# Transformer layer with rotary chunk attention, masked cross scores and routed experts

A Trainium2 kernel in raw Bass, and a series of changes to it. Each change is traced through the code, then its result is given.

The kernel runs four batches of eight attention steps through `batches`: batch 0 and batch 3 are unrolled, and batches 1 and 2 form a `Fori` loop. The tensor engine projects, scores, transposes and weighs into PSUM, the scalar and vector engines evacuate PSUM as high and low halves, and GPSIMD finishes the rotary embedding and the cross scores. The residual, cross-score and router work of batch p runs as `post_dve(p, l)` and its counterparts one batch later, inside the steps of batch p + 1, or after `batches` for batch 3. The PSUM tensor `ot` is shared in time by transposes, attention outputs and router logits, and every hand-over is ordered by explicit semaphore counts. After the batches, tokens are sorted by expert through `scratch`, multiplied segment by segment and scattered to `out`.

## The inputs

The reference program's inputs, by name, type and shape:

~~~text
x: float32 [4, 256, 256]
ctx_512: float32 [4, 256, 64]
mask_SxS2_bk1: bool [256, 256]
mask_BxS2_bf0: bool [4, 256]
L0_attn_wq: float32 [256, 2048]
L0_attn_wk: float32 [256, 512]
L0_attn_wv: float32 [256, 512]
L0_attn_wo: float32 [2048, 256]
L0_xattn_Wq: float32 [64, 64]
L0_xattn_bq: float32 [64]
L0_xattn_Wk: float32 [64, 64]
L0_xattn_bk: float32 [64]
L0_ffn_weight: float32 [256, 256]
L0_ffn_scale: float32 [256]
L0_ffn_expert_masks: float32 [32, 256, 256]
L0_ffn_router_w: float32 [32, 256]
~~~

## The kernel

This version passes the check below. Parts that the changes do not touch are left out, as marked.

~~~python
import concourse.bass as bass
from concourse import mybir
from contextlib import ExitStack
B, S, H = 4, 256, 256
NH, NG, D = 16, 4, 128
HG = NH // NG
CHUNK, NCH, TOPK = 32, 8, 4
E_N = 32
CTX = 64
P = 128
KC = H // P
TT = S // P
NT = B * TT
STEPS = NG * 2
SEGS = NT + E_N - 1
ROW = 264
EPS = 1e-5
SCALE = float(D) ** -0.5
NEG = -1.0e30
NCAND = NCH - 1
USES = {0: ["K", "Q", "V0", "V1"], 1: ["Q"], 2: ["K", "Q"], 3: ["Q"],
        4: ["K", "Q"], 5: ["Q"], 6: ["K", "Q"], 7: ["Q"]}
USE0 = {l: sum(len(USES[m]) for m in range(l)) for l in range(9)}
ROPE0 = {l: sum(u in ("K", "Q") for m in range(l) for u in USES[m]) for l in range(9)}
N_USE, N_ROPE, PRE = USE0[8], ROPE0[8], 3
SLICES = ["K", "Q0", "V", "Q1", "O0", "Q2", "Q3", "O1", "O2", "O3"]
EARLY = 4
LATE = {0: [4, 5], 2: [6, 7], 4: [8], 5: [9]}
RAW_E = 12
def program(nc, x, ctxT, smask, kmask, wq, wk, wv, wo, xwq, xwk, xbias, ffw, ffscale, masks, rw, cosT, sinT, ident, consts, tri, causal, out, scratch):
    fp32, f32r, bf16 = mybir.dt.float32, mybir.dt.float32r, mybir.dt.bfloat16
    u32, i32, u8 = mybir.dt.uint32, mybir.dt.int32, mybir.dt.uint8
    ALU, ACT, AX = mybir.AluOpType, mybir.ActivationFunctionType, mybir.AxisListType
    with ExitStack() as ctx:
        def sb(name, shape, dt=fp32):
            return ctx.enter_context(nc.sbuf_tensor(name, shape, dt))
        def pb(name, shape, dt=fp32):
            return ctx.enter_context(nc.psum_tensor(name, shape, dt))
        sems = {}
        def sem(name):
            sems[name] = ctx.enter_context(nc.semaphore(name))
            return sems[name]
# ... lines 43 to 97 left out
        def sorted_T(kc):
            return (qt if kc == 0 else swap)[:, :, :, :].rearrange("p a b c -> p (a b c)")
# ... lines 100 to 107 left out
        token = con[:, 160:168]
        mx = [small[:, 4 * i:4 * i + 4] for i in range(2)]
        nm = [small[:, 8 + 4 * i:12 + 4 * i] for i in range(2)]
        sums = [small[:, 16 + 4 * i:20 + 4 * i] for i in range(2)]
        rsum = [small[:, 24 + 4 * i:28 + 4 * i] for i in range(2)]
        gate = small[:, 32:46].rearrange("p (h n) -> p h n", h=2)
        rank = small[:, 48:62].rearrange("p (h n) -> p h n", h=2)
        selb = small[:, 64:80].rearrange("p (h n) -> p h n", h=2)
        bn = small[:, 80:92].rearrange("p (t s) -> p t s", t=2)
        mv = small[:, 92:96].rearrange("p (t s) -> p t s", t=2)
        rstd = small[:, 96:98]
        bn2 = small[:, 100:112].rearrange("p (t s) -> p t s", t=2)
        mv2 = small[:, 112:116].rearrange("p (t s) -> p t s", t=2)
        rstd2 = small[:, 116:118]
        xmx, xnm, xsum, xrs = (small[:, 120 + 2 * i:122 + 2 * i] for i in range(4))
        xany = small[:, 128:130]
        logit = small[:, 136:200].rearrange("p (t e) -> p t e", t=2)
        lnm, lsum = small[:, 200:202], small[:, 202:204]
        cmp = small[:, 208:208 + 196].rearrange("p (a m) -> p a m", m=2 * NCAND)
        cmp_gt = cmp[:, :, 0:NCAND].rearrange("p (h n) m -> p h n m", h=2)
        cmp_eq = cmp[:, :, NCAND:].rearrange("p (h n) m -> p h n m", h=2)
        eidx = small[:, 404:406]
        proj = pb("proj", [P, 2, 512])
        sc = pb("sc", [P, 4, 512])
        ot = pb("ot", [P, 512])
        y = pb("y", [P, TT, H])
        ld_x, ld_w, ld_c, ld_m = sem("ld_x"), [sem(f"ld_w{i}") for i in range(len(SLICES))], sem("ld_c"), sem("ld_m")
        w_hi_ok, w_lo_ok = sem("w_hi_ok"), sem("w_lo_ok")
        xnr_ok, xt_full, xt_hi_ok, xt_lo_ok = sem("xnr_ok"), sem("xt_full"), sem("xt_hi_ok"), sem("xt_lo_ok")
        pj_full, pj_act, pj_dve = sem("pj_full"), sem("pj_act"), sem("pj_dve")
        pool_t2, rope_ok, km_ok = sem("pool_t2"), sem("rope_ok"), sem("km_ok")
        sc_full, nm_ok, exp_ok, pn_ok = sem("sc_full"), sem("nm_ok"), sem("exp_ok"), sem("pn_ok")
        pt_full, pt_hi_ok, pt_lo_ok = sem("pt_full"), sem("pt_hi_ok"), sem("pt_lo_ok")
        pv_full, ot_hi_ok, ot_lo_ok, o_done = sem("pv_full"), sem("ot_hi_ok"), sem("ot_lo_ok"), sem("o_done")
        d_sm, d_nm, d_ln, d_post = sem("d_sm"), sem("d_nm"), sem("d_ln"), sem("d_post")
        x1_ok, qc_ok, xm_ok, xs_ok = sem("x1_ok"), sem("qc_ok"), sem("xm_ok"), sem("xs_ok")
        xnm_ok, xexp_ok, xn3_ok, x3_full, x3_ok = sem("xnm_ok"), sem("xexp_ok"), sem("xn3_ok"), sem("x3_full"), sem("x3_ok")
        lg_m, lg_x = sem("lg_m"), sem("lg_x")
        lg_full, lg_ok, lnm_ok, lexp_ok, row_ok = sem("lg_full"), sem("lg_ok"), sem("lnm_ok"), sem("lexp_ok"), sem("row_ok")
        ld_x2 = sem("ld_x2")
        mb_ok, pace = sem("mb_ok"), sem("pace")
        rs_add, rs2_add = sem("rs_add"), sem("rs2_add")
        mv_ok, rs_ok, mv2_ok, rs2_ok = sem("mv_ok"), sem("rs_ok"), sem("mv2_ok"), sem("rs2_ok")
        p_bias, p_w = sem("p_bias"), sem("p_w")
        su_pe, su_act, su_dve, su_pool = sem("su_pe"), sem("su_act"), sem("su_dve"), sem("su_pool")
        tl = {n: sem("tl_" + n) for n in ("oh", "pe", "dve", "slot", "scat", "back", "xn", "xt", "xte", "reg", "seg", "stage", "acc", "out")}
        def use(b, l, name):
            return PRE + N_USE * b + USE0[l] + USES[l].index(name)
        def bank(l, name):
            return (PRE + USE0[l] + USES[l].index(name)) % 2
        def rope(b, l, name):
            return PRE + N_ROPE * b + ROPE0[l] + (0 if name == "K" or l % 2 else 1)
        def need(eng, s, n):
            if not isinstance(n, int) or n > 0:
                eng.wait_ge(s, n)
        def batches(eng, body):
            body(0, True, False)
            with eng.Fori(1, B - 1) as b:
                body(b, False, False)
            body(B - 1, False, True)
        def w(name, part):
            t = w_hi if part == 0 else w_lo
            return t[:, SLICES.index(name), :]
        PARTS = ((0, 0), (0, 1), (1, 0))
        def segments(eng, body):
            for k in range(3):
                body(k, k)
            with eng.Fori(3, SEGS, 3) as j:
                for k in range(3):
                    body(j + k, k)
        block = ctx.enter_context(nc.Block())
        @block.sync
        def _(sp):
            xr = x.rearrange("b (t p) n -> p (b t) n", p=P)
            wsrc = {"K": wk, "V": wv}
            wsrc.update({f"Q{g}": wq[:, g * 1024:(g + 1) * 1024] for g in range(NG)})
            wsrc.update({f"O{g}": wo[:, g * 1024:(g + 1) * 1024] for g in range(NG)})
            def load_w(i):
                sp.dma_start(raw[SLICES[i]], wsrc[SLICES[i]]).then_inc(ld_w[i], 16)
            sp.dma_start(rows[:, 0:TT, 0:H], xr[:, 0:TT]).then_inc(ld_x, 16)
            load_w(0)
            load_w(1)
            for i in range(2, len(SLICES)):
                load_w(i)
                if i == 3:
                    sp.dma_start(rows[:, TT:NT, 0:H], xr[:, TT:NT]).then_inc(ld_x2, 16)
            for i in range(8):
                if 4 * i == RAW_E:
                    sp.wait_ge(w_lo_ok, len(SLICES))
                    sp.wait_ge(w_hi_ok, len(SLICES))
                if i == 2:
                    sp.wait_ge(su_pe, 8)
                if i % 2 == 0 and i > 0:
                    sp.wait_ge(ld_m, 16 * i)
                sp.dma_start(experts[:, 4 * i:4 * i + 4].rearrange("p e k o -> p (e k o)"),
                             masks[:, 4 * i * KC * H:4 * (i + 1) * KC * H]).then_inc(ld_m, 16)
            sp.wait_ge(tl["scat"], 16 * NT)
            sp.dma_start(xscore[:, :, :], scratch.rearrange("(i p) n -> p i n", p=P)).then_inc(tl["back"], 16)
        @block.gpsimd
        def _(pool):
# ... lines 208 to 212 left out
            def inverse_std(mv_, rstd_, s_in, n, s_out, s_add):
                pool.wait_ge(s_in, n)
                nc.gpsimd.tensor_tensor(rstd_, mv_[:, :, 1], eps2, ALU.add).then_inc(s_add, 1)
                pool.wait_ge(s_add, n)
                nc.gpsimd.tensor_tensor(rstd_, rstd_, neg_half2, ALU.pow).then_inc(s_out, 1)
            def rotate(i, r, n_, width, dst, free_sem, free_n):
                sw = swap[:, i % 2, 0:width, :]
                pool.wait_ge(pj_act, n_ + 1)
                nc.gpsimd.tensor_tensor(sw, sw, sin_sb[:, :].unsqueeze(1).to_broadcast([P, width, S]), ALU.mult).then_inc(pool_t2, 1)
                pool.wait_ge(pj_dve, n_ + 1)
                pool.wait_ge(pool_t2, r + 1)
                nc.gpsimd.tensor_tensor(dst, dst, sw, ALU.add).then_inc(rope_ok, 1)
# ... lines 225 to 229 left out
            def body(b, first, last):
                for l in range(STEPS):
# ... lines 232 to 247 left out
                    e_ap = experts[:, bass.ds(b * STEPS + l, 1), :, :].rearrange("p a k o -> p (a k o)")
                    nc.gpsimd.tensor_tensor(e_ap, e_ap, tern_flat, ALU.mult).then_inc(p_w, 1)
                    if l == 3 and not last:
                        inverse_std(mv, rstd, mv_ok, b + 2, rs_ok, rs_add)
# ... lines 252 to 255 left out
            def cross_scores(p):
                pool.wait_ge(qc_ok, p + 1)
                if isinstance(p, int) and p == 0:
                    pool.wait_ge(su_dve, 6)
                nc.gpsimd.tensor_tensor(post[:, :, :], post[:, :, :], xscore[:, bass.ds(TT * p, TT), 0:S], ALU.mult).then_inc(xs_ok, 1)
                pool.wait_ge(xs_ok, 2 * p + 1)
                pool.wait_ge(mb_ok, 2 * p + 2)
                nc.gpsimd.tensor_tensor(post[:, :, :], post[:, :, :], bias_x[:, :, :], ALU.add).then_inc(xs_ok, 1)
            batches(pool, body)
            inverse_std(mv2, rstd2, mv2_ok, 2 * B - 1, rs2_ok, rs2_add)
# ... lines 266 to 269 left out
            for i in range(NT):
                if i == 0:
                    pool.wait_ge(tl["slot"], 1)
                nc.gpsimd.indirect_dma_start(scratch, bass.IndirectOffsetOnAxis(slot_u[:, i:i + 1], 0),
                                             rows[:, i, :], None).then_inc(tl["scat"], 16)
            pool.wait_ge(tl["acc"], SEGS)
            pool.wait_ge(tl["dve"], 30)
            for i in range(NT):
                nc.gpsimd.indirect_dma_start(out, bass.IndirectOffsetOnAxis(tok_u[:, i:i + 1], 0),
                                             xscore[:, i, 0:H], None).then_inc(tl["out"], 16)
            pool.wait_ge(tl["out"], 16 * NT)
        @block.scalar
        def _(act):
# ... lines 283 to 290 left out
            def split_hi(i):
                act.wait_ge(ld_w[i], 16)
                nc.scalar.activation(w_hi[:, i, :], raw[SLICES[i]], ACT.Copy).then_inc(w_hi_ok, 1)
            def copy_ot(dst, s_):
                nc.scalar.activation(dst, ot[:, :], ACT.Copy).then_inc(s_, 1)
            def halves(i, r, n_, bk, width):
                act.wait_ge(pj_full, n_ + 1)
                need(act, rope_ok, r - 1)
                src = proj[:, bk, 0:width * S].rearrange("p (h s) -> p h s", h=width)
                nc.scalar.activation(swap[0:64, i % 2, 0:width, :], src[64:128], ACT.Copy)
                nc.scalar.activation(swap[64:128, i % 2, 0:width, :], src[0:64], ACT.Copy).then_inc(pj_act, 1)
            for i in range(4):
                act.wait_ge(su_pe, i + 1)
# ... lines 304 to 314 left out
            def pt_hi(v):
                act.wait_ge(pt_full, v + 1)
                need(act, pv_full, v)
                q = (v if isinstance(v, int) else None)
                return q
            def body(b, first, last):
                for l in range(STEPS):
# ... lines 322 to 330 left out
                    def swaps():
                        if not (last and l >= 6):
                            for name in USES[l]:
                                if name in ("K", "Q"):
                                    i = PRE + ROPE0[l] + (0 if name == "K" or l % 2 else 1)
                                    halves(i, rope(b, l, name), use(b, l, name), bank(l, name), 1 if name == "K" else 2)
# ... lines 337 to 353 left out
                    if l == 0:
                        for i, name in enumerate(("V0", "V1")):
                            act.wait_ge(pj_full, use(b, 0, name) + 1)
                            nc.scalar.activation(v_hi[:, i, :], proj[:, bank(0, name), :], ACT.Copy).then_inc(pj_act, 1)
                    if first:
                        for i in LATE.get(l, ()):
# ... lines 360 to 362 left out
            def post_act(p, l):
# ... lines 364 to 372 left out
                if l == 7:
                    act.wait_ge(lnm_ok, p + 1)
                    for t in range(TT):
                        i = nc.scalar.activation(logit[:, t, :], logit[:, t, :], ACT.Exp, bias=lnm[:, t:t + 1],
# ... lines 377 to 379 left out
            V = B * STEPS
# ... lines 381 to 394 left out
            def stage(j, k):
                tile_col = act.value_load(seg_i[0:1, 0, bass.ds(j, 1)], min_val=0, max_val=(NT - 1) * P)
                if k is not None:
                    need(act, tl["seg"], j - 2)
                for kc in range(KC):
                    i = nc.scalar.activation(stage_x[:, k, kc, :], sorted_T(kc)[:, bass.ds(tile_col, P)], ACT.Copy)
                i.then_inc(tl["stage"], 1)
            segments(act, stage)
        @block.vector
        def _(dve):
            def tt(out_, a, b_, op):
                return nc.vector.tensor_tensor(out_, a, b_, op)
            def carrier():
                dve.sem_inc(pace, 1)
            class Chain:
                def __init__(self, s, per):
                    self.s, self.per, self.base, self.n = s, per, 0, 0
                def at(self, base):
                    self.base, self.n = base, 0
                def __call__(self, ins, carry=False):
                    self.n += 1
                    ins.then_inc(self.s, 1)
                    dve.wait_ge(self.s, self.base + self.n)
                    if carry:
                        carrier()
            def split_lo(i):
                dve.wait_ge(w_hi_ok, i + 1)
                nc.vector.tensor_tensor(w_lo[:, i, :], raw[SLICES[i]], w_hi[:, i, :].bitcast(fp32), ALU.subtract).then_inc(w_lo_ok, 1)
            def row_stats(chain, src, bn_, mv_, done):
                carrier()
                for t in range(TT):
                    i = nc.vector.bn_stats(bn_[:, t, :], src[:, t, :])
                chain(i, carry=True)
                for t in range(TT):
                    i = nc.vector.bn_aggr(mv_[:, t, :], bn_[:, t, :])
                i.then_inc(done, 1)
            def row_apply(src, dst, mv_, rstd_, done):
                for t in range(TT):
                    i = nc.vector.tensor_scalar(dst[:, t, :], src[:, t, :], mv_[:, t, 0:1], rstd_[:, t:t + 1], ALU.subtract, ALU.mult)
                i.then_inc(done, 1)
            LN_N = 1
            ln = Chain(d_ln, LN_N)
            def norm_stats(b):
                ln.at(b * LN_N)
                if isinstance(b, int) and b == 0:
                    dve.wait_ge(ld_x, 16)
                else:
                    dve.wait_ge(ld_x2, 16)
                row_stats(ln, rows[:, bass.ds(TT * b, TT), 0:H], bn, mv, mv_ok)
            def norm_apply(b):
                need(dve, xt_full, b)
                dve.wait_ge(rs_ok, b + 1)
                row_apply(rows[:, bass.ds(TT * b, TT), 0:H], xnrow, mv, rstd, xnr_ok)
            def xt_lo():
                return nc.vector.tensor_tensor(xnT_lo[:, :, :].rearrange("p k s -> p (k s)"), ot[:, :],
                                               xnT_hi[:, :, :].rearrange("p k s -> p (k s)").bitcast(fp32), ALU.subtract).then_inc(xt_lo_ok, 1)
            def times_cos(n_, bk, width, dst):
                dve.wait_ge(pj_act, n_ + 1)
                tt(dst, proj[:, bk, 0:width * S].rearrange("p (h s) -> p h s", h=width),
                   cos_sb[:, :].unsqueeze(1).to_broadcast([P, width, S]), ALU.mult).then_inc(pj_dve, 1)
            def chunk_sums(g, u, r):
                dve.wait_ge(rope_ok, r + 1)
                nc.vector.tensor_reduce(kt[:, g % 2, S:S + NCH], kt[:, g % 2, 0:S].rearrange("p (n c) -> p n c", c=CHUNK),
                                        AX.X, ALU.add).then_inc(km_ok, 1)
            norm_stats(0)
            nc.vector.memset(small[:, 64:80], 0.0).then_inc(su_dve, 1)
            dve.sem_inc(lg_ok, 1)
            norm_apply(0)
            dve.wait_ge(su_pool, 64)
            for i in range(2):
                split_lo(i)
            dve.wait_ge(xt_full, 1)
            dve.wait_ge(xt_hi_ok, 1)
            xt_lo()
            for i in range(2, 3):
                split_lo(i)
# ... lines 471 to 478 left out
            nc.vector.tensor_copy(cau_bf[:, :], cau_f[:, :]).then_inc(su_dve, 1)
            nc.vector.tensor_scalar(tern_flat, tern_flat, 2.0, 1.0, ALU.mult, ALU.min).then_inc(d_nm, 1)
            dve.wait_ge(d_nm, 1)
            nc.vector.tensor_scalar(tern_flat, tern_flat, -1.0, 12582912.0, ALU.max, ALU.add).then_inc(d_nm, 1)
            dve.wait_ge(d_nm, 2)
            nc.vector.tensor_scalar(tern_flat, tern_flat, 12582912.0, None, ALU.subtract).then_inc(su_dve, 1)
            dve.wait_ge(su_dve, 3)
            tt(tern[:, :, :], tern[:, :, :], fs_sb[:, :].unsqueeze(1).to_broadcast([P, KC, H]), ALU.mult).then_inc(su_dve, 1)
            for i in range(2):
                dve.wait_ge(su_pe, 6 + 2 * i)
                nc.vector.tensor_scalar(xscore[:, 4 * i:4 * i + 4, 0:S], sc[:, 2 * i:2 * i + 2, :].rearrange("p a (t n) -> p (a t) n", t=2), CTX ** -0.5, None, ALU.mult).then_inc(su_dve, 1)
            SM_N, NM_N = 5, 2
            sm, nrm = Chain(d_sm, SM_N), Chain(d_nm, NM_N)
            def softmax_max(v, l):
# ... lines 493 to 513 left out
                dve.wait_ge(d_nm, 2 + NM_N * v + 1)
                nc.vector.tensor_scalar(nm[q], mx[q], -SCALE, None, ALU.mult).then_inc(nm_ok, 1)
            def normalise(v, l):
                q = l % 2
                dve.wait_ge(exp_ok, v + 1)
                nc.vector.reciprocal(rsum[q], sums[q]).then_inc(d_nm, 1)
                dve.wait_ge(d_nm, 2 + NM_N * v + 2)
                for h in range(2):
                    nc.vector.tensor_scalar(probs[:, h, 0:P], probs[:, h, 0:P], rsum[q][:, h:h + 1], None, ALU.mult)
                    i = nc.vector.tensor_scalar(probs[:, h, P:384], probs[:, h, P:384], rsum[q][:, 2 + h:3 + h], None, ALU.mult)
                i.then_inc(pn_ok, 1)
            def pt_lo(v1, q):
                dve.wait_ge(pt_hi_ok, v1 + 1)
                tt(pT_lo[:, :, :], sc[:, 2 * q:2 * q + 2, 0:384], pT_hi[:, :, :].bitcast(fp32), ALU.subtract).then_inc(pt_lo_ok, 1)
            def ot_lo(v1):
                dve.wait_ge(ot_hi_ok, v1 + 1)
                tt(oT_lo[:, :, :].rearrange("p k s -> p (k s)"), ot[:, :], oT_hi[:, :, :].rearrange("p k s -> p (k s)").bitcast(fp32),
                   ALU.subtract).then_inc(ot_lo_ok, 1)
            def body(b, first, last):
                for l in range(STEPS):
# ... lines 534 to 537 left out
                    def cosines():
                        if not (last and l >= 6):
                            for name in USES[l]:
                                if name == "K":
                                    g = (l // 2 + 1) % NG
                                    times_cos(use(b, l, name), bank(l, name), 1, kt[:, g % 2:g % 2 + 1, 0:S])
                                if name == "Q":
                                    times_cos(use(b, l, name), bank(l, name), 2, qt[:, l % 2])
# ... lines 546 to 555 left out
                    if l == 0:
                        for i, name in enumerate(("V0", "V1")):
                            dve.wait_ge(pj_act, use(b, 0, name) + 1)
                            tt(v_lo[:, i, :], proj[:, bank(0, name), :], v_hi[:, i, :].bitcast(fp32), ALU.subtract).then_inc(pj_dve, 1)
                    if "K" in USES[l] and not (last and l >= 6):
                        chunk_sums((l // 2 + 1) % NG, 4 * b + l // 2 + 1, rope(b, l, "K"))
                    if first:
                        for i in LATE.get(l, ()):
                            split_lo(i)
                    if l == 3 and not last:
                        norm_stats(b + 1)
                    if l == 4 and not last:
                        norm_apply(b + 1)
                    if not first:
                        post_dve(b - 1, l)
            POST_N = 8
            pc = Chain(d_post, POST_N)
            def post_dve(p, l):
                base = p * POST_N
                r2 = rows[:, bass.ds(TT * p, TT), 0:H]
                if l == 1:
                    dve.wait_ge(o_done, STEPS * (p + 1))
                    tt(r2, r2, y[:, :, :], ALU.add).then_inc(x1_ok, 1)
                    pc.at(base)
                    dve.wait_ge(x1_ok, p + 1)
                    row_stats(pc, r2, bn2, mv2, mv2_ok)
                if l == 0:
                    if isinstance(p, int) and p == 0 or not isinstance(p, int):
                        dve.wait_ge(p_bias, 32)
                    tt(bias_x[:, :, :], smask_sb[:, :, :], kmask_sb[:, bass.ds(p, 1), :].to_broadcast([P, TT, S]), ALU.max).then_inc(mb_ok, 1)
                    dve.wait_ge(mb_ok, 2 * p + 1)
                    nc.vector.tensor_scalar(bias_x[:, :, :], bias_x[:, :, :], NEG, None, ALU.mult).then_inc(mb_ok, 1)
                if l == 2:
                    dve.wait_ge(rs2_ok, 2 * p + 1)
                    row_apply(r2, post, mv2, rstd2, qc_ok)
                if l == 3:
                    dve.wait_ge(xs_ok, 2 * p + 2)
                    pc.at(base + 1)
                    pc(nc.vector.tensor_reduce(xmx, post[:, :, :], AX.X, ALU.max))
                    nc.vector.tensor_scalar(xnm, xmx, -1.0, None, ALU.mult).then_inc(xnm_ok, 1)
                if l == 4:
                    dve.wait_ge(xexp_ok, p + 1)
                    pc.at(base + 2)
                    pc(nc.vector.tensor_scalar(xany, xmx, NEG / 2, None, ALU.is_gt))
                    pc(tt(xsum, xsum, xany, ALU.mult))
                    pc(nc.vector.reciprocal(xrs, xsum))
                    pc(tt(xrs, xrs, xany, ALU.mult))
                    for t in range(TT):
                        i = nc.vector.scalar_tensor_tensor(rows[:, bass.ds(TT * p + t, 1), 0:H].rearrange("p a n -> p (a n)"), post[:, t, :], xrs[:, t:t + 1],
                                                           rows[:, bass.ds(TT * p + t, 1), 0:H].rearrange("p a n -> p (a n)"), ALU.mult, ALU.add)
                    i.then_inc(xm_ok, 1)
                    dve.wait_ge(xm_ok, p + 1)
                    row_stats(pc, r2, bn2, mv2, mv2_ok)
                if l == 5:
                    dve.wait_ge(rs2_ok, 2 * p + 2)
                    row_apply(r2, post, mv2, rstd2, xn3_ok)
                if l == 7:
                    dve.wait_ge(lg_full, p + 1)
                    nc.vector.tensor_copy(logit, ot[:, 0:TT * E_N].rearrange("p (t e) -> p t e", t=TT)).then_inc(lg_ok, 1)
                    dve.wait_ge(lg_ok, p + 2)
                    carrier()
                    for t in range(TT):
                        nc.vector.max(lg8x[:, t, :], logit[:, t, :]).then_inc(lg_m, 1)
                    dve.wait_ge(lg_m, 2 * p + 2)
                    nc.vector.tensor_scalar(lnm, lg8x[:, :, 0], -1.0, None, ALU.mult).then_inc(d_post, 1)
                    dve.wait_ge(d_post, base + 8)
                    carrier()
                    for t in range(TT):
                        nc.vector.max_index(idxx[:, t, :], lg8x[:, t, :], logit[:, t, :]).then_inc(lg_x, 1)
                    dve.wait_ge(lg_x, 2 * p + 2)
                    dve.wait_ge(d_post, base + 8)
                    nc.vector.tensor_scalar(rows[:, bass.ds(TT * p, TT), 256:257].rearrange("p t a -> p (t a)"), idxx[:, :, 0],
                                            float(E_N - 1), None, ALU.min).then_inc(lnm_ok, 1)
                    nc.vector.tensor_copy(rows[:, bass.ds(TT * p, TT), 259:260].rearrange("p t a -> p (t a)"), mv2[:, :, 0])
                    nc.vector.tensor_copy(rows[:, bass.ds(TT * p, TT), 260:261].rearrange("p t a -> p (t a)"), rstd2)
                    dve.wait_ge(lexp_ok, p + 1)
                    nc.vector.reciprocal(rows[:, bass.ds(TT * p, TT), 257:258].rearrange("p t a -> p (t a)"), lsum).then_inc(row_ok, 1)
            batches(dve, body)
            V = B * STEPS
            pt_lo(V - 1, 1)
            ot_lo(V - 1)
            for l in range(STEPS):
                post_dve(B - 1, l)
            tc = Chain(tl["dve"], 0)
            dve.wait_ge(row_ok, B)
            tc(nc.vector.tensor_copy(rows[:, :, 258], token))
            tc(nc.vector.memset(rows[:, :, 261:264], 0.0))
            tc(nc.vector.memset(zero256, 0.0))
            oh3 = oh.rearrange("p (i e) -> p i e", i=NT)
# ... lines 645 to 672 left out
            nc.vector.tensor_copy(seg_i[:, 1, 0:SEGS], exp_f)
            tc(nc.vector.scalar_tensor_tensor(seg_f[:, :], tile_f, float(E_N), exp_f, ALU.mult, ALU.add))
            tc(nc.vector.tensor_copy(seg_i[:, 3, 0:SEGS], seg_f[:, :]))
            nc.vector.nop().then_inc(tl["reg"], 1)
            xns = xnrow
            for i in range(NT):
                dve.wait_ge(tl["back"], 16)
                need(dve, tl["xt"], i - 1)
                nc.vector.tensor_scalar(xns[:, i % 2, :], xscore[:, i, 0:H], xscore[:, i, 259:260], xscore[:, i, 260:261],
                                        ALU.subtract, ALU.mult).then_inc(tl["xn"], 1)
            m3 = mask_w.rearrange("p (i e) -> p i e", i=NT)
            tc(tt(m3, xscore[:, :, 256].unsqueeze(2).to_broadcast([P, NT, E_N]), iota_e.unsqueeze(1).to_broadcast([P, NT, E_N]), ALU.is_equal))
            tc(tt(m3, m3, xscore[:, :, 257].unsqueeze(2).to_broadcast([P, NT, E_N]), ALU.mult))
            tc(nc.vector.tensor_copy(tok_u[:, :], xscore[:, :, 258]))
            while tc.n < 30:
                tc(nc.vector.memset(small[:, 500:501], 0.0))
            xs_flat = xscore[:, :, :].rearrange("p i n -> p (i n)")
            def accumulate(j, k):
                row_col = dve.value_load(seg_i[0:1, 2, bass.ds(j, 1)], min_val=0, max_val=(NT - 1) * ROW)
                m_col = dve.value_load(seg_i[0:1, 3, bass.ds(j, 1)], min_val=0, max_val=NT * E_N - 1)
                dve.wait_ge(tl["seg"], j + 1)
                need(dve, tl["acc"], j)
                acc = xs_flat[:, bass.ds(row_col, H)]
                nc.vector.scalar_tensor_tensor(acc, sc[:, k, 0:H], mask_w[:, bass.ds(m_col, 1)], acc, ALU.mult, ALU.add).then_inc(tl["acc"], 1)
            segments(dve, accumulate)
        @block.tensor
        def _(pe):
# ... lines 700 to 706 left out
            def transposes(src):
                for t in range(TT):
                    for kc in range(KC):
                        i = nc.tensor.transpose(ot[:, kc * S + t * P:kc * S + (t + 1) * P], src[:, t, kc * P:(kc + 1) * P], id_sb[:, :])
                return i
            transposes(xnrow).then_inc(xt_full, 1)
            pe.wait_ge(su_act, 4)
            for i in range(NT):
# ... lines 715 to 717 left out
                if i % 2:
                    xs.then_inc(su_pe, 1)
            def project(name, b, l, n_, bk, g):
                need(pe, pj_act, n_ - 1)
                need(pe, pj_dve, n_ - 1)
# ... lines 723 to 734 left out
                else:
                    t = int(name[1])
                    for n, (a, c) in enumerate(PARTS):
                        for kc in range(KC):
                            i = mm(proj[:, bk, :], (xnT_hi if c == 0 else xnT_lo)[:, kc, t * P:(t + 1) * P],
                                   w("V", a)[:, kc * 512:(kc + 1) * 512], start=(n + kc == 0), stop=(n == 2 and kc == KC - 1))
                i.then_inc(pj_full, 1)
            def scores(v, l, u):
                q, g = l % 2, l // 2
                r = 2 + v if isinstance(v, int) and v < 2 else None
                need(pe, pt_hi_ok, v - 1)
                need(pe, pt_lo_ok, v - 1)
                for h in range(2):
                    bk = sc[:, 2 * q + h, :]
                    mm(bk[:, 0:P], qt[:, q, h, 0:P], kt[:, g % 2, 0:P], start=True, stop=False)
                    mm(bk[:, 0:P], id_bf[:, :], cau_bf[:, :], start=False, stop=True)
                    mm(bk[:, P:P + S + NCH], qt[:, q, h, P:S], kt[:, g % 2, :], start=True, stop=False)
                    i = mm(bk[:, S:S + P], id_bf[:, :], cau_bf[:, :], start=False, stop=True)
                i.then_inc(sc_full, 1)
            def transpose_probs(v, q):
                pe.wait_ge(pn_ok, v + 1)
                for h in range(2):
                    for n in range(3):
                        i = nc.tensor.transpose(sc[:, 2 * q + h, n * P:(n + 1) * P], probs[:, h, n * P:(n + 1) * P], id_sb[:, :])
                i.then_inc(pt_full, 1)
            def weigh(v, g):
                pe.wait_ge(pt_lo_ok, v + 1)
                pe.wait_ge(pt_hi_ok, v + 1)
                need(pe, ot_hi_ok, v)
                need(pe, ot_lo_ok, v)
                for h in range(2):
                    for n, (a, c) in enumerate(PARTS):
                        vv, pp = (v_hi, v_lo)[a], (pT_hi, pT_lo)[c]
                        mm(ot[:, h * S:(h + 1) * S], vv[:, 0, g * D:(g + 1) * D], pp[:, h, 0:S], start=(n == 0), stop=False)
                        i = mm(ot[:, h * S + P:(h + 1) * S], vv[:, 1, g * D:(g + 1) * D], pp[:, h, S:384], start=False, stop=(n == 2))
                i.then_inc(pv_full, 1)
            def output(v, l):
                pe.wait_ge(ot_hi_ok, v + 1)
                pe.wait_ge(ot_lo_ok, v + 1)
                for h in range(2):
                    hh = 2 * (l % 2) + h
                    for t in range(TT):
                        for n, (a, c) in enumerate(PARTS):
                            i = mm(y[:, t, :], (oT_hi, oT_lo)[a][:, h, t * P:(t + 1) * P], w(f"O{l // 2}", c)[:, hh * H:(hh + 1) * H],
                                   start=(l == 0 and h == 0 and t == 0 and n == 0), stop=(l == 7 and h == 1 and n == 2), skip_group_check=True)
                i.then_inc(o_done, 1)
# ... lines 781 to 785 left out
            def body(b, first, last):
                for l in range(STEPS):
                    v = b * STEPS + l
                    def projections():
                        if last and l >= 6:
                            return
                        for name in USES[l]:
                            if name[0] == "V":
                                continue
                            g = ((l + 2) // 2) % NG
                            if first:
                                pe.wait_ge(w_lo_ok, SLICES.index(f"Q{g}") + 1)
                            project(name, b, l, use(b, l, name), bank(l, name), g)
                    if first and l < 2:
                        pe.wait_ge(rope_ok, 2 + l)
                    else:
                        lv = (l - 2) % STEPS
                        pe.wait_ge(rope_ok, rope(b if l >= 2 else b - 1, lv, "Q") + 1)
                    pe.wait_ge(km_ok, NG * b + l // 2 + 1)
                    if first and l == 0:
# ... lines 806 to 816 left out
                    if not (first and l < 2):
                        if first and l % 2 == 0:
                            pe.wait_ge(w_lo_ok, SLICES.index(f"O{(l - 2) // 2}") + 1)
                        if l == 2:
                            need(pe, x1_ok, b)
                        output(v - 2, (l - 2) % STEPS)
                    if not (first and l == 0):
                        if l == 6 and not last:
                            pe.wait_ge(xt_hi_ok, b + 2)
                            pe.wait_ge(xt_lo_ok, b + 2)
                        if not first and l == 7:
                            pe.wait_ge(x3_ok, b)
                        if not first and l == 0 and not (isinstance(b, int) and b == 1):
                            pe.wait_ge(lg_ok, b)
                        if first and l == 1:
                            pass
                        if l == 1:
                            pe.wait_ge(pj_dve, use(b, 0, "V1") + 1)
                            pe.wait_ge(pj_act, use(b, 0, "V1") + 1)
                        weigh(v - 1, ((l - 1) % STEPS) // 2)
                    if l == 6:
                        if not last:
                            pe.wait_ge(xt_hi_ok, b + 2)
# ... lines 840 to 850 left out
            def post_pe(p, l, v):
# ... lines 852 to 856 left out
                if l == 7:
                    pe.wait_ge(x3_ok, p + 1)
                    pe.wait_ge(ot_hi_ok, v)
                    pe.wait_ge(ot_lo_ok, v)
                    for t in range(TT):
                        for kc in range(KC):
                            i = mm(ot[:, t * E_N:(t + 1) * E_N], post[:, kc, t * P:(t + 1) * P], rw_sb[:, kc, :], start=(kc == 0), stop=(kc == KC - 1))
                    i.then_inc(lg_full, 1)
            batches(pe, body)
            V = B * STEPS
            transpose_probs(V - 1, 1)
            output(V - 2, 6)
            pe.wait_ge(lg_ok, B)
            weigh(V - 1, NG - 1)
            output(V - 1, 7)
            for l in range(STEPS):
                post_pe(B - 1, l, V)
            pe.wait_ge(tl["oh"], 1)
            pe.wait_ge(p_bias, 48)
            mm(proj[:, 0, 0:256], tri_sb[:, 0, :], oh, start=True, stop=True).then_inc(tl["pe"], 1)
            mm(proj[:, 1, 0:256], tri_sb[:, 1, :], oh, start=True, stop=True).then_inc(tl["pe"], 1)
            for i in range(NT):
                pe.wait_ge(tl["xn"], i + 1)
                need(pe, tl["xte"], i - 3)
                for kc in range(KC):
                    t_ = nc.tensor.transpose(sc[:, i % 4, kc * P:(kc + 1) * P], xnrow[:, i % 2, kc * P:(kc + 1) * P], id_sb[:, :])
                t_.then_inc(tl["xt"], 1)
            pe.wait_ge(tl["xte"], NT)
            pe.wait_ge(tl["reg"], 1)
            pe.wait_ge(p_w, E_N)
            def segment(j, k):
                ex = pe.value_load(seg_i[0:1, 1, bass.ds(j, 1)], min_val=0, max_val=E_N - 1)
                pe.wait_ge(tl["stage"], j + 1)
                need(pe, tl["acc"], j - 2)
                for kc in range(KC):
                    i = mm(sc[:, k, 0:H], stage_x[:, k, kc, :], experts[:, bass.ds(ex, 1), kc, :].rearrange("p a n -> p (a n)"),
                           start=(kc == 0), stop=(kc == KC - 1))
                i.then_inc(tl["seg"], 1)
            segments(pe, segment)
def kernel(x, ctx_512, mask_SxS2_bk1, mask_BxS2_bf0, L0_attn_wq, L0_attn_wk, L0_attn_wv, L0_attn_wo, L0_xattn_Wq,
           L0_xattn_bq, L0_xattn_Wk, L0_xattn_bk, L0_ffn_weight, L0_ffn_scale, L0_ffn_expert_masks, L0_ffn_router_w):
    import numpy as np
    import concourse.bacc as bacc
    from concourse.bass_utils import run_bass_kernel_spmd
    def lay(a):
        return np.ascontiguousarray(a)
    def bits(a):
        return lay(a)
    inv = (1.0 / np.float32(10000.0) ** (np.arange(0, D, 2, dtype=np.float32) / np.float32(D))).astype(np.float32)
    ang = (np.arange(S, dtype=np.float32)[:, None] * inv[None, :]).astype(np.float32)
    cos, sin = np.cos(ang).astype(np.float32).T, np.sin(ang).astype(np.float32).T
    p_, f_ = np.arange(P)[:, None], np.arange(P)[None, :]
    con = np.zeros((P, 256), np.float32)
    past = np.arange(NCAND)[None, :] < (P // CHUNK + p_ // CHUNK)
    con[:, 0:7] = np.where(past, 0.0, NEG)
    con[:, 8:15] = np.where(past, NEG, 0.0)
    n_ = np.arange(NCAND)
    con[:, 16:65] = (n_[None, :] < n_[:, None]).astype(np.float32).reshape(1, -1)
    con[:, 72:104] = np.arange(E_N)
    con[:, 104:104 + SEGS] = np.arange(SEGS)
    con[:, 144:151] = P * np.arange(1, NT)
    con[:, 152:159] = np.arange(1, NT)
    con[:, 176:178], con[:, 178:180] = EPS, -0.5
    con[:, 160:168] = P * np.arange(NT)[None, :] + p_
    tri = np.stack([(p_ < f_) * 1.0, np.ones((P, P))], 1).astype(np.float32)
    def by_slices(a, cols):
        return lay(a.reshape(KC, P, -1, cols).transpose(1, 2, 0, 3).reshape(P, -1))
# ... lines 924 to 948 left out
    for name, a in arrays.items():
        feeds[f"in_{name}_dram"] = a
        args.append(nc.dram_tensor(f"in_{name}_dram", a.shape, mybir.dt.from_np(a.dtype), kind="ExternalInput").ap())
    out = nc.dram_tensor("out_0_dram", (B * S, H), mybir.dt.float32, kind="ExternalOutput").ap()
    scratch = nc.dram_tensor("scratch_rows", (B * S, ROW), mybir.dt.float32, kind="Internal").ap()
# ... lines 954 to 957 left out
~~~

## The check

Each version is built for the chip and then run in the instruction-level simulator with its race detector on. The run must end, and the outputs must be finite and agree with the reference within bounds. A version can fail by a data race (a PSUM bank conflict among them), a semaphore race, a deadlock, NaN or inf, wrong values, a read of memory that it has not written, or a refusal by the build. The simulator fills memory that was never written with NaN and refuses most reads of bytes that still belong to an earlier tile.

## Change 1, to the kernel above

~~~diff
--- before.py
+++ after.py
@@ -827,7 +827,7 @@
                         if not first and l == 7:
                             pe.wait_ge(x3_ok, b)
                         if not first and l == 0 and not (isinstance(b, int) and b == 1):
-                            pe.wait_ge(lg_ok, b)
+                            pe.wait_ge(lg_ok, b - 1)
                         if first and l == 1:
                             pass
                         if l == 1:
@@ -866,7 +866,7 @@
             V = B * STEPS
             transpose_probs(V - 1, 1)
             output(V - 2, 6)
-            pe.wait_ge(lg_ok, B)
+            pe.wait_ge(lg_ok, B - 1)
             weigh(V - 1, NG - 1)
             output(V - 1, 7)
             for l in range(STEPS):
~~~

The change lowers by one the `lg_ok` count that the tensor engine waits for before `weigh`, at step 0 of later batches and in the last `weigh(V - 1, NG - 1)`. Two things are to be checked: whether the copy of `ot` into `logit` is complete before `weigh` in the batch body overwrites `ot`, and whether the same order holds for the `weigh` after `batches`.

During batch b - 1, `post_dve(p, l)` runs with p = b - 2, so step 7 there copies the logits of p from `ot` into `logit`. The setup `dve.sem_inc(lg_ok, 1)` plus p + 1 copies make the count p + 2 = b. The new threshold b - 1 is one short: at b = 2 the setup increment alone meets it. `weigh(v - 1, ...)` with v = 8b also waits `pe.wait_ge(pt_lo_ok, v + 1)`, which is 8b here. Exactly one split, `pt_lo(V - 1, 1)`, is left after `batches(dve, body)`, so splits lag one step and slot 8b - 1 is split in batch b, behind the copy. Before that, `dve.wait_ge(lg_ok, p + 2)` holds the vector queue until the copy's own increment, which the Trainium skill's page "PSUM — Partial Sum Buffer" says fires on completion. The order holds.

For the last `weigh`, `lg_ok` of 3 proves only copies 0 and 1. Its `pt_lo_ok` threshold is 32, met only by the call after `batches`, which follows `post_dve(2, 7)` and its wait for 4. Copy 2 has read `ot`.

Verdict: it passes the check.

Result: the version passed the check.

## Change 2, on top of change 1

~~~diff
--- before.py
+++ after.py
@@ -458,7 +458,6 @@
                                         AX.X, ALU.add).then_inc(km_ok, 1)
             norm_stats(0)
             nc.vector.memset(small[:, 64:80], 0.0).then_inc(su_dve, 1)
-            dve.sem_inc(lg_ok, 1)
             norm_apply(0)
             dve.wait_ge(su_pool, 64)
             for i in range(2):
@@ -582,6 +581,7 @@
                 if l == 0:
                     if isinstance(p, int) and p == 0 or not isinstance(p, int):
                         dve.wait_ge(p_bias, 32)
+                    need(dve, xs_ok, 2 * p)
                     tt(bias_x[:, :, :], smask_sb[:, :, :], kmask_sb[:, bass.ds(p, 1), :].to_broadcast([P, TT, S]), ALU.max).then_inc(mb_ok, 1)
                     dve.wait_ge(mb_ok, 2 * p + 1)
                     nc.vector.tensor_scalar(bias_x[:, :, :], bias_x[:, :, :], NEG, None, ALU.mult).then_inc(mb_ok, 1)
@@ -612,7 +612,7 @@
                 if l == 7:
                     dve.wait_ge(lg_full, p + 1)
                     nc.vector.tensor_copy(logit, ot[:, 0:TT * E_N].rearrange("p (t e) -> p t e", t=TT)).then_inc(lg_ok, 1)
-                    dve.wait_ge(lg_ok, p + 2)
+                    dve.wait_ge(lg_ok, p + 1)
                     carrier()
                     for t in range(TT):
                         nc.vector.max(lg8x[:, t, :], logit[:, t, :]).then_inc(lg_m, 1)
@@ -684,6 +684,7 @@
             tc(tt(m3, xscore[:, :, 256].unsqueeze(2).to_broadcast([P, NT, E_N]), iota_e.unsqueeze(1).to_broadcast([P, NT, E_N]), ALU.is_equal))
             tc(tt(m3, m3, xscore[:, :, 257].unsqueeze(2).to_broadcast([P, NT, E_N]), ALU.mult))
             tc(nc.vector.tensor_copy(tok_u[:, :], xscore[:, :, 258]))
+            print("tail links", tc.n)
             while tc.n < 30:
                 tc(nc.vector.memset(small[:, 500:501], 0.0))
             xs_flat = xscore[:, :, :].rearrange("p i n -> p (i n)")
~~~

The change removes the initial increment of `lg_ok`, lowers the vector engine's wait on it to `p + 1`, adds a wait on `xs_ok` before `bias_x` is rewritten, and prints `tc.n`. Two things are to be checked: whether every remaining `lg_ok` threshold matches the new count, and whether `xs_ok` reaches `2 * p` without `cross_scores` depending on the `bias_x` write that waits for it.

With the setup increment gone, `lg_ok` rises only at the copy in `post_dve(p, 7)`, so it stands at p + 1 after copy p. `dve.wait_ge(lg_ok, p + 1)` therefore needs this batch's own copy before `nc.vector.max` reads `logit`. On the tensor engine, step 0 of batch b must follow the copy of p = b - 2, whose count is b - 1, the threshold in the version it starts from: 1 at b = 2 and 2 at b = 3. At b = 1 it is 0, and no logits precede it. The last `weigh` waits for B - 1 = 3, which is copies 0, 1 and 2. Every threshold fits.

`cross_scores` adds two to `xs_ok` per call, so 2p means calls 0 to p - 1. Call p - 1 waits for `qc_ok` of p and `mb_ok` of 2p, both produced by `post_dve(p - 1, ...)` at steps 2 and 0, ahead of the guarded write. Step 3 of that same pass already waited for `xs_ok` of 2p. The new wait arrives satisfied, and `print` emits no instruction.

Verdict: it passes the check.

Result: the version passed the check.

## Change 3, to the kernel above

~~~diff
--- before.py
+++ after.py
@@ -577,11 +577,13 @@
                     dve.wait_ge(o_done, STEPS * (p + 1))
                     tt(r2, r2, y[:, :, :], ALU.add).then_inc(x1_ok, 1)
                     pc.at(base)
+                    need(dve, row_ok, p)
                     dve.wait_ge(x1_ok, p + 1)
                     row_stats(pc, r2, bn2, mv2, mv2_ok)
                 if l == 0:
                     if isinstance(p, int) and p == 0 or not isinstance(p, int):
                         dve.wait_ge(p_bias, 32)
+                    need(dve, xs_ok, 2 * p)
                     tt(bias_x[:, :, :], smask_sb[:, :, :], kmask_sb[:, bass.ds(p, 1), :].to_broadcast([P, TT, S]), ALU.max).then_inc(mb_ok, 1)
                     dve.wait_ge(mb_ok, 2 * p + 1)
                     nc.vector.tensor_scalar(bias_x[:, :, :], bias_x[:, :, :], NEG, None, ALU.mult).then_inc(mb_ok, 1)
@@ -866,7 +868,7 @@
             V = B * STEPS
             transpose_probs(V - 1, 1)
             output(V - 2, 6)
-            pe.wait_ge(lg_ok, B)
+            pe.wait_ge(lg_ok, B - 1)
             weigh(V - 1, NG - 1)
             output(V - 1, 7)
             for l in range(STEPS):
~~~

The change adds vector-engine waits on `row_ok` before `row_stats` and on `xs_ok` before `bias_x` is rewritten, and lowers the final `lg_ok` wait to `B - 1`. Two things are to be checked: whether both added waits are always satisfied by work that does not itself wait on them, and whether the last `weigh` writes `ot` only after the preceding copy into `logit` has read it.

`row_ok` gains one at the reciprocal that ends `post_dve(p, 7)`. The wait in `post_dve(p, 1)` asks for p, which is the reciprocals of passes 0 to p - 1; all stand earlier in the vector program, and none lies behind this wait. At p = 3 in the tail the three needed come from batches 1, 2 and 3. `xs_ok` gains two per `cross_scores`, and 2p asks for calls 0 to p - 1. `post_dve(p - 1, 3)` already waits `dve.wait_ge(xs_ok, 2 * p + 2)`, which is 2p for that pass. Both added waits close no circle.

The setup increment is still present, so copies 0, 1 and 2 bring `lg_ok` to 4, and B - 1 = 3 leaves copy 2 unproven by that line. `weigh(V - 1, NG - 1)` then waits for `pt_lo_ok` of 32. The 32nd increment comes from `pt_lo(V - 1, 1)` after `batches(dve, body)`. Ahead of it, `post_dve(2, 7)` executes `dve.wait_ge(lg_ok, p + 2)`, which is 4 and needs copy 2 complete. `ot` is read before `weigh` writes it.

Verdict: it passes the check.

Result: the version passed the check.

## Change 4, on top of change 2

~~~diff
--- before.py
+++ after.py
@@ -120,7 +120,7 @@
         mv2 = small[:, 112:116].rearrange("p (t s) -> p t s", t=2)
         rstd2 = small[:, 116:118]
         xmx, xnm, xsum, xrs = (small[:, 120 + 2 * i:122 + 2 * i] for i in range(4))
-        xany = small[:, 128:130]
+        lg8 = small[:, 128:136]
         logit = small[:, 136:200].rearrange("p (t e) -> p t e", t=2)
         lnm, lsum = small[:, 200:202], small[:, 202:204]
         cmp = small[:, 208:208 + 196].rearrange("p (a m) -> p a m", m=2 * NCAND)
@@ -144,7 +144,6 @@
         xnm_ok, xexp_ok, xn3_ok, x3_full, x3_ok = sem("xnm_ok"), sem("xexp_ok"), sem("xn3_ok"), sem("x3_full"), sem("x3_ok")
         lg_m, lg_x = sem("lg_m"), sem("lg_x")
         lg_full, lg_ok, lnm_ok, lexp_ok, row_ok = sem("lg_full"), sem("lg_ok"), sem("lnm_ok"), sem("lexp_ok"), sem("row_ok")
-        ld_x2 = sem("ld_x2")
         mb_ok, pace = sem("mb_ok"), sem("pace")
         rs_add, rs2_add = sem("rs_add"), sem("rs2_add")
         mv_ok, rs_ok, mv2_ok, rs2_ok = sem("mv_ok"), sem("rs_ok"), sem("mv2_ok"), sem("rs2_ok")
@@ -190,7 +189,7 @@
             for i in range(2, len(SLICES)):
                 load_w(i)
                 if i == 3:
-                    sp.dma_start(rows[:, TT:NT, 0:H], xr[:, TT:NT]).then_inc(ld_x2, 16)
+                    sp.dma_start(rows[:, TT:NT, 0:H], xr[:, TT:NT]).then_inc(ld_x, 16)
             for i in range(8):
                 if 4 * i == RAW_E:
                     sp.wait_ge(w_lo_ok, len(SLICES))
@@ -436,10 +435,7 @@
             ln = Chain(d_ln, LN_N)
             def norm_stats(b):
                 ln.at(b * LN_N)
-                if isinstance(b, int) and b == 0:
-                    dve.wait_ge(ld_x, 16)
-                else:
-                    dve.wait_ge(ld_x2, 16)
+                dve.wait_ge(ld_x, 16 if isinstance(b, int) and b == 0 else 32)
                 row_stats(ln, rows[:, bass.ds(TT * b, TT), 0:H], bn, mv, mv_ok)
             def norm_apply(b):
                 need(dve, xt_full, b)
@@ -449,7 +445,7 @@
                 return nc.vector.tensor_tensor(xnT_lo[:, :, :].rearrange("p k s -> p (k s)"), ot[:, :],
                                                xnT_hi[:, :, :].rearrange("p k s -> p (k s)").bitcast(fp32), ALU.subtract).then_inc(xt_lo_ok, 1)
             def times_cos(n_, bk, width, dst):
-                dve.wait_ge(pj_act, n_ + 1)
+                dve.wait_ge(pj_full, n_ + 1)
                 tt(dst, proj[:, bk, 0:width * S].rearrange("p (h s) -> p h s", h=width),
                    cos_sb[:, :].unsqueeze(1).to_broadcast([P, width, S]), ALU.mult).then_inc(pj_dve, 1)
             def chunk_sums(g, u, r):
@@ -567,7 +563,7 @@
                         norm_apply(b + 1)
                     if not first:
                         post_dve(b - 1, l)
-            POST_N = 8
+            POST_N = 5
             pc = Chain(d_post, POST_N)
             def post_dve(p, l):
                 base = p * POST_N
@@ -576,6 +572,7 @@
                     dve.wait_ge(o_done, STEPS * (p + 1))
                     tt(r2, r2, y[:, :, :], ALU.add).then_inc(x1_ok, 1)
                     pc.at(base)
+                    need(dve, row_ok, p)
                     dve.wait_ge(x1_ok, p + 1)
                     row_stats(pc, r2, bn2, mv2, mv2_ok)
                 if l == 0:
@@ -584,7 +581,7 @@
                     need(dve, xs_ok, 2 * p)
                     tt(bias_x[:, :, :], smask_sb[:, :, :], kmask_sb[:, bass.ds(p, 1), :].to_broadcast([P, TT, S]), ALU.max).then_inc(mb_ok, 1)
                     dve.wait_ge(mb_ok, 2 * p + 1)
-                    nc.vector.tensor_scalar(bias_x[:, :, :], bias_x[:, :, :], NEG, None, ALU.mult).then_inc(mb_ok, 1)
+                    nc.vector.tensor_scalar(bias_x[:, :, :], bias_x[:, :, :], -3.0e38, 10.0, ALU.mult, ALU.mult).then_inc(mb_ok, 1)
                 if l == 2:
                     dve.wait_ge(rs2_ok, 2 * p + 1)
                     row_apply(r2, post, mv2, rstd2, qc_ok)
@@ -596,10 +593,7 @@
                 if l == 4:
                     dve.wait_ge(xexp_ok, p + 1)
                     pc.at(base + 2)
-                    pc(nc.vector.tensor_scalar(xany, xmx, NEG / 2, None, ALU.is_gt))
-                    pc(tt(xsum, xsum, xany, ALU.mult))
                     pc(nc.vector.reciprocal(xrs, xsum))
-                    pc(tt(xrs, xrs, xany, ALU.mult))
                     for t in range(TT):
                         i = nc.vector.scalar_tensor_tensor(rows[:, bass.ds(TT * p + t, 1), 0:H].rearrange("p a n -> p (a n)"), post[:, t, :], xrs[:, t:t + 1],
                                                            rows[:, bass.ds(TT * p + t, 1), 0:H].rearrange("p a n -> p (a n)"), ALU.mult, ALU.add)
@@ -618,14 +612,13 @@
                         nc.vector.max(lg8x[:, t, :], logit[:, t, :]).then_inc(lg_m, 1)
                     dve.wait_ge(lg_m, 2 * p + 2)
                     nc.vector.tensor_scalar(lnm, lg8x[:, :, 0], -1.0, None, ALU.mult).then_inc(d_post, 1)
-                    dve.wait_ge(d_post, base + 8)
+                    dve.wait_ge(d_post, base + 5)
                     carrier()
                     for t in range(TT):
                         nc.vector.max_index(idxx[:, t, :], lg8x[:, t, :], logit[:, t, :]).then_inc(lg_x, 1)
                     dve.wait_ge(lg_x, 2 * p + 2)
-                    dve.wait_ge(d_post, base + 8)
-                    nc.vector.tensor_scalar(rows[:, bass.ds(TT * p, TT), 256:257].rearrange("p t a -> p (t a)"), idxx[:, :, 0],
-                                            float(E_N - 1), None, ALU.min).then_inc(lnm_ok, 1)
+                    dve.wait_ge(d_post, base + 5)
+                    nc.vector.tensor_copy(rows[:, bass.ds(TT * p, TT), 256:257].rearrange("p t a -> p (t a)"), idxx[:, :, 0]).then_inc(lnm_ok, 1)
                     nc.vector.tensor_copy(rows[:, bass.ds(TT * p, TT), 259:260].rearrange("p t a -> p (t a)"), mv2[:, :, 0])
                     nc.vector.tensor_copy(rows[:, bass.ds(TT * p, TT), 260:261].rearrange("p t a -> p (t a)"), rstd2)
                     dve.wait_ge(lexp_ok, p + 1)
@@ -902,7 +895,7 @@
     def lay(a):
         return np.ascontiguousarray(a)
     def bits(a):
-        return lay(a)
+        return lay(a).view(np.uint8)
     inv = (1.0 / np.float32(10000.0) ** (np.arange(0, D, 2, dtype=np.float32) / np.float32(D))).astype(np.float32)
     ang = (np.arange(S, dtype=np.float32)[:, None] * inv[None, :]).astype(np.float32)
     cos, sin = np.cos(ang).astype(np.float32).T, np.sin(ang).astype(np.float32).T
~~~

The change merges `ld_x2` into `ld_x`, starts `times_cos` on `pj_full`, drops `xany` and the index clamp, rescales the mask bias, renumbers `d_post`, adds a `row_ok` wait and views `bits` as bytes. Two things are to be checked: whether `ld_x` at 16 proves the first `rows` load has landed, and whether `post` and `xrs` stay finite for every mask row.

The load of `rows[:, 0:TT, 0:H]` and the load of `rows[:, TT:NT, 0:H]` issued at `i == 3` now each add 16 to `ld_x`. Between them SP only issues `load_w(0)` to `load_w(3)`; no wait places the second load after the vector engine's wait for 16. Each load spans 128 partitions and runs on 16 DMA engines. The Trainium skill's page "DMA: Bandwidth & Descriptors" states that every engine posts its own +1, and that two transfers in flight on one semaphore fill each other's count. Fifteen engines done with the first load plus one of them done with the second make 16 while eight partitions are missing. `norm_stats(0)` may then read `rows` unlanded: a semaphore race.

The bias is a second risk. A mask value of 1 becomes -3.0e38 times 10, past the fp32 range, hence -inf. A row with every key masked has `xmx` at -inf and `xnm` at +inf, whose sum is NaN, and the `xany` factors are gone. That code runs one batch later; `norm_stats(0)` opens the vector program and is met first.

Verdict: it fails with a semaphore race.

Result: the version failed with a semaphore race.

~~~text
SemaphoreRace: SP (I-57) increments semaphore 100:ld_x from 16 to 32 and is not ordered after DVE (I-1298)'s wait for it >= 16, which can be met by SP (I-52) (incremented it to 16) and also by this update: on hardware the wait may pass after either.
~~~

## Change 5, on top of change 2

~~~diff
--- before.py
+++ after.py
@@ -458,6 +458,7 @@
                                         AX.X, ALU.add).then_inc(km_ok, 1)
             norm_stats(0)
             nc.vector.memset(small[:, 64:80], 0.0).then_inc(su_dve, 1)
+            dve.sem_inc(lg_ok, 1)
             norm_apply(0)
             dve.wait_ge(su_pool, 64)
             for i in range(2):
@@ -576,6 +577,7 @@
                     dve.wait_ge(o_done, STEPS * (p + 1))
                     tt(r2, r2, y[:, :, :], ALU.add).then_inc(x1_ok, 1)
                     pc.at(base)
+                    need(dve, row_ok, p)
                     dve.wait_ge(x1_ok, p + 1)
                     row_stats(pc, r2, bn2, mv2, mv2_ok)
                 if l == 0:
~~~

The change restores the initial `dve.sem_inc(lg_ok, 1)` and adds a vector-engine wait on `row_ok` before the first `row_stats` of `post_dve`. Two things are to be checked: whether the wait for `lg_ok` at `p + 1` proves that this batch's copy into `logit` is complete before `nc.vector.max` reads it, and whether `weigh` overwrites `ot` only after that copy has read it.

`dve.sem_inc(lg_ok, 1)` puts `lg_ok` at 1 before any copy. Copies 0 to p - 1 raise it to p + 1, and copy p raises it to p + 2. The vector engine still waits `dve.wait_ge(lg_ok, p + 1)`, a count already present when copy p is issued. At p = 0 the threshold is 1 and setup alone meets it. The next lines are `carrier()`, which is only `dve.sem_inc(pace, 1)`, and `nc.vector.max(lg8x[:, t, :], logit[:, t, :])`, which at t = 0 reads the first 32 of the 64 `logit` columns that the copy is writing in `small`. The Trainium skill's page "VectorE: DVE Perf Modes" states that the DRAIN does not make a same-engine read-after-write safe, and here no wait covers the copy. This is a data race.

On the tensor engine the threshold b - 1 is also one short: at b = 2 it is 1, which the setup increment meets with no copy made, so that wait orders nothing and `weigh` is left with its `pt_lo_ok` and `pt_hi_ok` waits. The `max` at p = 0 runs in batch 1, step 7, ahead of that `weigh`, and is met first. The `row_ok` wait counts only earlier passes and covers neither.

Verdict: it fails with a data race.

Result: the version failed with a data race.

~~~text
RaceCondition: Single-core race (core 0)
READ(small) without proper synchronization with prior op WRITE(small) which is DVE instruction #422, but this READ is only synchronized with DVE instructions through #421.
Prior Instruction I-2234 : DVE TensorCopy wait:S[lg_full]>=R[DVE_DVE_batches_fori_1635_i_snap_1638] out=[dt.float32@small_set+136:[[512, 128], [1, 64]]] in=[dt.float32@ot_set:[[512, 128], [1, 64]]]  update:S[lg_ok]++1
Current Instruction I-2237 : DVE Max out=[dt.float32@lg8x_set:[[16, 128], [1, 8]]] in=[dt.float32@small_set+136:[[512, 128], [1, 32]]]  update:S[lg_m]++1
~~~
